# A change to a kernel

A Trainium2 kernel in raw Bass. Each change is traced through the code before it is run; then its result is given, and at the end why.

## The kernel

This version passes the check below. Parts that the changes do not touch are left out, as marked.

~~~python
from contextlib import ExitStack
import numpy as np
import concourse.bass as bass
from concourse import mybir
F32 = mybir.dt.float32
BF16 = mybir.dt.bfloat16
I32 = mybir.dt.int32
U32 = mybir.dt.uint32
U8 = mybir.dt.uint8
ALU = mybir.AluOpType
ACT = mybir.ActivationFunctionType
AX = mybir.AxisListType
P = 128
D = 128
B = 4
S = 256
QT = S // P
# ... lines 18 to 27 left out
    def end(self, name):
        assert self.names[self.turn % len(self.names)] == name, (self.names[self.turn % len(self.names)], name)
        self.turn += 1
        return self.sem, 1
    def done(self, name, turn=0):
        return self.sem, turn * len(self.names) + self.place[name]
# ... lines 34 to 37 left out
def lasting(chip, name, names):
    of = chip.lasting.get(name)
    chip.lasting[name] = Steps(of.sem, names, of.begun + of.turn) if of else Steps(chip.stay.enter_context(chip.nc.semaphore(name)), names)
    return chip.lasting[name]
def fp(handle):
    return handle[tuple(slice(None) for _ in handle.shape)]
def stage_sems(nc, ctx, label):
    return [ctx.enter_context(nc.semaphore(f"{label}_{e}_steps")) for e in ("pe", "dve", "act", "pool")] + \
        [ctx.enter_context(nc.semaphore(f"{label}_loads"))]
# ... lines 47 to 50 left out
        sb = lambda n, s: ctx.enter_context(nc.sbuf_tensor(f"{label}_{n}", s, F32))
        self.y = sb("y", [P, QT, D])
        self.stats = sb("stats", [P, QT, 6])
        self.mv = sb("mv", [P, QT, 2])
        self.rstd = sb("rstd", [P, QT])
def tail_dve(nc, eng, chip, t, dve, pool, turn, addend, residual, seq=None, of=""):
# ... lines 57 to 60 left out
        last = nc.vector.bn_stats(t.stats[:, q, :], t.y[:, q, :])
# ... lines 62 to 65 left out
        last = nc.vector.bn_aggr(t.mv[:, q, :], t.stats[:, q, :])
# ... lines 67 to 69 left out
        last = nc.vector.tensor_scalar(chip.x_tok[:, seq, q, :], t.y[:, q, :], t.mv[:, q, 0:1], t.rstd[:, q:q + 1],
                                       ALU.subtract, ALU.mult)
    last.then_inc(*dve.end("normed" + of))
def tail_pool(nc, eng, chip, t, dve, pool, turn, of=""):
# ... lines 74 to 76 left out
    nc.gpsimd.tensor_tensor(fp(t.rstd), fp(t.rstd), chip.neghalf[:, 0:QT], ALU.pow).then_inc(*pool.end("rstd" + of))
# ... lines 78 to 80 left out
        last = nc.vector.bn_stats(t.stats[:, q, :], t.y[:, q, :])
# ... lines 82 to 86 left out
        last = nc.vector.bn_aggr(t.mv[:, q, :], t.stats[:, q, :])
# ... lines 88 to 91 left out
        last = nc.vector.tensor_scalar(chip.x_tok[:, b, q, :], t.y[:, q, :], t.mv[:, q, 0:1], t.rstd[:, q:q + 1], ALU.subtract, ALU.mult)
# ... lines 93 to 102 left out
class Count:
# ... lines 104 to 106 left out
        self.before, self.by = self.value, by
# ... lines 108 to 111 left out
    def landed(self):
        self.value += 16
        return self.sem, 16
    def of(self, k):
        return self.sem, self.before + self.by * (k + 1)
# ... lines 117 to 121 left out
    def end(self, name):
        assert self.names[self.turn] == name, (self.names[self.turn], name)
        self.turn += 1
        return self.count.one()
    def done(self, name):
        return self.count.of(self.place[name])
def counted(chip, name, by=1):
    if name not in chip.counts:
        chip.counts[name] = Count(chip.stay.enter_context(chip.nc.semaphore(name)))
    return chip.counts[name].begin(by)
def stepped(chip, name, names):
    return Named(counted(chip, name), names)
# ... lines 134 to 136 left out
    def __init__(self, nc, chip, ctx, label, NH, NK, turn_at=None):
        sb = lambda n, s, dt=F32: ctx.enter_context(nc.sbuf_tensor(f"{label}_{n}", s, dt))
# ... lines 139 to 142 left out
        self.last = self.U - 1
# ... lines 144 to 158 left out
        self.headed, self.inverted, self.attended = count("headed"), count("inverted"), count("attended")
# ... lines 160 to 163 left out
        self.slots = (B - 1) * G + self.close_at + 3
# ... lines 165 to 173 left out
        self.order = [self.misc[at] for at in sorted(self.misc)]
# ... lines 175 to 188 left out
    for at in range(0, P, STRIP):
# ... lines 190 to 203 left out
        for at in range(0, P, STRIP):
            eng.dma_start(h.k[at:at + h.hd, :, b, :], k1[at:at + STRIP, i, n * h.NK:(n + 1) * h.NK]).then_inc(*h.heads_in[b].landed())
def strips_shift(sp, h, between=None):
# ... lines 207 to 224 left out
        last = nc.scalar.activation(keys, fp(chip.ones).unsqueeze(1).to_broadcast([P, h.G, 512]), ACT.Copy)
    last.then_inc(*h.padded_k.one())
def strips_pe(nc, eng, chip, h, vhead, v_ready, mask=None, early=None, late=None, ahead={}):
    ps = chip.ps
# ... lines 229 to 309 left out
    for slot in range(h.slots):
        for u in range(h.U):
# ... lines 312 to 327 left out
            if (slot, u) in h.misc:
# ... lines 329 to 332 left out
                kind, b, m = job
# ... lines 334 to 336 left out
def strips_act(nc, eng, chip, h, attT=None):
    ps = chip.ps
    for slot in range(h.slots):
# ... lines 340 to 360 left out
def strips_dve(nc, eng, chip, h, c, heads_of, addend, late=None):
    ps = chip.ps
    def maxima(t, u):
# ... lines 364 to 411 left out
    for slot in range(h.slots):
        for u in range(h.U):
            if h.here(slot):
                maxima(slot, u)
            if (slot, u) in h.misc:
                kind, b, m = h.misc[slot, u]
# ... lines 418 to 429 left out
        h.added, self.stats, self.var = count("added"), count("stats"), count("var")
        self.raised, self.rstd, self.normed = count("raised"), count("rstd"), count("normed")
# ... lines 432 to 438 left out
        last = nc.tensor.transpose(chip.ps[:, MISC, qt * P:(qt + 1) * P], att[:, qt, :], chip.ident[:, :])
# ... lines 440 to 444 left out
        last = nc.tensor.matmul(out, attT[:, b % 2, qt * P:(qt + 1) * P], wo, start=True, stop=bo is None)
# ... lines 446 to 450 left out
        last = nc.tensor.transpose(chip.ps[:, bank, x * P:(x + 1) * P], chip.x_tok[:, PAIR * i + x // QT, x % QT, :], chip.ident[:, :])
# ... lines 452 to 525 left out
def l0_attn(nc, chip):
    with ExitStack() as ctx:
        sb = lambda n, s, dt=F32: ctx.enter_context(nc.sbuf_tensor(f"l0a_{n}", s, dt))
# ... lines 529 to 531 left out
        N = PAIR * S
# ... lines 533 to 538 left out
        ps, w = chip.ps, chip.w
# ... lines 540 to 681 left out
        sb = lambda n, s, dt=F32: ctx.enter_context(nc.sbuf_tensor(f"l3x_{n}", s, dt))
# ... lines 683 to 688 left out
        ps, w = chip.ps, chip.w
# ... lines 690 to 790 left out
        sb = lambda n, s, dt=F32: ctx.enter_context(nc.sbuf_tensor(f"l2a_{n}", s, dt))
        h = Strips(nc, chip, ctx, "l2a", 16, S)
        c = Closing(nc, chip, ctx, "l2a", h)
        pairs, N = range(B // PAIR), PAIR * S
# ... lines 795 to 798 left out
        ps, w = chip.ps, chip.w
# ... lines 800 to 900 left out
def l1_attn(nc, chip):
    with ExitStack() as ctx:
        sb = lambda n, s, dt=F32: ctx.enter_context(nc.sbuf_tensor(f"l1a_{n}", s, dt))
# ... lines 904 to 906 left out
        N = PAIR * S
# ... lines 908 to 917 left out
        ps, w = chip.ps, chip.w
# ... lines 919 to 1091 left out
def l3_attn(nc, chip):
    with ExitStack() as ctx:
        sb = lambda n, s: ctx.enter_context(nc.sbuf_tensor(f"l3a_{n}", s, F32))
        PAIRS, TILES = B // PAIR, PAIR * QT
        N = PAIR * S
        pe_s, dve_s, act_s, pool_s, _ = stage_sems(nc, ctx, "l3a")
        xT, rest = sb("xT", [P, PAIRS, N]), sb("rest", [P, PAIRS, TILES, D])
        low, ex, feature, v = sb("low", [P, PAIRS, 2, N]), sb("ex", [P, PAIRS, 2, N]), sb("feature", [P, PAIRS, 2, N]), sb("v", [P, PAIRS, TILES, D])
        kv, oT, y = sb("kv", [P, PAIRS, PAIR, D]), sb("oT", [P, PAIRS, N]), sb("y", [P, PAIRS, TILES, D])
        stats, mv, rstd = sb("stats", [P, PAIRS, TILES, 6]), sb("mv", [P, PAIRS, TILES, 2]), sb("rstd", [P, PAIRS, TILES])
        ps, w = chip.ps, chip.w
# ... lines 1103 to 1107 left out
        pool = Steps(pool_s, ["rest"] + both("vareps", "rstd"))
        Q, K = 0, 1
# ... lines 1110 to 1194 left out
        def _(eng):
# ... lines 1196 to 1221 left out
            def attended(i):
# ... lines 1223 to 1244 left out
        sb = lambda k, s: ctx.enter_context(nc.sbuf_tensor(f"{label}_{k}", s, F32))
        self.n, self.tiles = n, tiles
        self.m, self.eq, self.best = sb("m", [P, tiles]), sb("eq", [P, tiles, n]), sb("best", [P, tiles])
def pick_steps(p):
    return [p + s for s in ("max", "eq", "cand", "best", "pick")]
# ... lines 1250 to 1280 left out
def l0_ffn(nc, chip):
    E, TILES, AHEAD = 8, B * QT, 3
    with ExitStack() as ctx:
        sb = lambda n, s: ctx.enter_context(nc.sbuf_tensor(f"l0f_{n}", s, F32))
# ... lines 1285 to 1287 left out
        gate, one, two = sb("gate", [P, TILES, E]), sb("one", [P, TILES, E]), sb("two", [P, TILES, E])
        mx, den = sb("mx", [P, TILES]), sb("den", [P, TILES])
        prod = sb("prod", [P, AHEAD, E, D])
        stats, mv, rstd = sb("stats", [P, TILES, 6]), sb("mv", [P, TILES, 2]), sb("rstd", [P, TILES])
        ps, w = chip.ps, chip.w
        each = lambda n, count=TILES: [f"{n}{i}" for i in range(count)]
        order = ["xT0", "xT1", "logits"] + each("experts", AHEAD) + ["gateT0"]
# ... lines 1295 to 1297 left out
        picks = pick_steps("first") + ["rest"] + pick_steps("second")
        closing = {4: ["stats0", "var0"], 5: ["normed0"], 6: ["stats1", "var1"], 7: ["normed1"]}
        order = ["xT0", "gmax", "shift", "den", "rden", "gate"] + picks + ["sel", "kept", "kden", "rkden", "weight"]
# ... lines 1301 to 1306 left out
        logits = ps[:, 6, 0:TILES * E].rearrange("p (t e) -> p t e", e=E)
# ... lines 1308 to 1363 left out
            nc.vector.scalar_tensor_tensor(fp(two), fp(one), -2.0, fp(gate), ALU.mult, ALU.add).then_inc(*dve.end("rest"))
# ... lines 1365 to 1369 left out
            nc.vector.tensor_tensor(fp(gate), fp(gate), fp(one), ALU.mult).then_inc(*dve.end("kept"))
# ... lines 1371 to 1375 left out
            nc.vector.tensor_tensor(fp(gate), fp(gate), wide(den), ALU.mult).then_inc(*dve.end("weight"))
# ... lines 1377 to 1437 left out
def l1_xattn(nc, chip):
    with ExitStack() as ctx:
        sb = lambda n, s: ctx.enter_context(nc.sbuf_tensor(f"l1x_{n}", s, F32))
        pe_s, dve_s, act_s, pool_s, _ = stage_sems(nc, ctx, "l1x")
        xT, qT, rest = sb("xT", [P, B, S]), sb("qT", [P, B, S]), sb("rest", [P, B, QT, D])
# ... lines 1443 to 1445 left out
        y, stats, mv, rstd = sb("y", [P, 2, QT, D]), sb("stats", [P, B, QT, 6]), sb("mv", [P, B, QT, 2]), sb("rstd", [P, B, QT])
        ps, w = chip.ps, chip.w
# ... lines 1448 to 1453 left out
        pool = Steps(pool_s, ["rest"] + [f"{s}{b}" for b in range(B) for s in ("vareps", "rstd")])
# ... lines 1455 to 1507 left out
        def _(eng):
# ... lines 1509 to 1515 left out
            def maxima(b):
# ... lines 1517 to 1648 left out
def l2_xattn(nc, chip):
    with ExitStack() as ctx:
        sb = lambda n, s: ctx.enter_context(nc.sbuf_tensor(f"l2x_{n}", s, F32))
        pe_s, dve_s, act_s, pool_s, _ = stage_sems(nc, ctx, "l2x")
        xT, xw, rest = sb("xT", [P, B, S]), sb("xw", [P, B, S]), sb("rest", [P, B, QT, D])
# ... lines 1654 to 1658 left out
        y, stats, mv, rstd = sb("y", [P, 2, QT, D]), sb("stats", [P, B, QT, 6]), sb("mv", [P, B, QT, 2]), sb("rstd", [P, B, QT])
        ps, w = chip.ps, chip.w
# ... lines 1661 to 1692 left out
        def _(eng):
# ... lines 1694 to 1714 left out
            def attended(b):
# ... lines 1716 to 1841 left out
        def _(eng):
# ... lines 1843 to 1861 left out
            def row(b):
# ... lines 1863 to 1883 left out
            def attended(b):
# ... lines 1885 to 1935 left out
def l0_xattn(nc, chip):
    H, DH, NK = 8, 64, S2 + S
    KT, PAIRS = NK // P, H // 2
    ITEMS, N = PAIRS * QT, B * PAIRS * QT
    with ExitStack() as ctx:
        sb = lambda n, s, dt=F32: ctx.enter_context(nc.sbuf_tensor(f"l0x_{n}", s, dt))
        sem = lambda n: ctx.enter_context(nc.semaphore(f"l0x_{n}"))
        z = sb("z", [P, KT, D])
        zs, zmv, zr = sb("zs", [P, KT, 6]), sb("zmv", [P, KT, 2]), sb("zr", [P, KT])
# ... lines 1945 to 1951 left out
        ys, ymv, yr = sb("ys", [P, QT, 6]), sb("ymv", [P, QT, 2]), sb("yr", [P, QT])
        os, omv, orr = sb("os", [P, QT, 6]), sb("omv", [P, QT, 2]), sb("or", [P, QT])
        ps, w = chip.ps, chip.w
        wq, wkv = w["L0_xattn_w_q"], w["L0_xattn_w_kv"]
        row, masks, rows_set = sem("row"), sem("masks"), sem("rows_set")
# ... lines 1957 to 1964 left out
        kept_s = Steps(sem("kept"), of_b(["kv0", "kv1"] + KINDS))
# ... lines 1966 to 1973 left out
        SET = lambda n: 3 * (n % 2)
# ... lines 1975 to 2015 left out
        def _(eng):
# ... lines 2017 to 2034 left out
            def kept(name, b):
                half = b % 2
# ... lines 2037 to 2051 left out
            def maxima(n):
# ... lines 2053 to 2059 left out
            def attended(n):
# ... lines 2061 to 2180 left out
        def _(eng):
# ... lines 2182 to 2215 left out
            def scores(n):
# ... lines 2217 to 2224 left out
                at, half = SET(n), b % 2
# ... lines 2226 to 2296 left out
    return np.ascontiguousarray(np.concatenate(rows, axis=2).reshape(n * P, -1))
def l2_ffn(nc, chip):
    E, F, T, TILES, N, RING = 8, 512, B * S, B * QT, L2_TILES, 6
    C = F // P
    ROW = 2 * F + C
    with ExitStack() as ctx:
        sb = lambda n, s, dt=F32: ctx.enter_context(nc.sbuf_tensor(f"l2f_{n}", s, dt))
        sem = lambda n: ctx.enter_context(nc.semaphore(f"l2f_{n}"))
        t, k = [Tail(nc, ctx, f"l2f{i}") for i in range(B)], Pick(nc, ctx, "l2f", E, TILES)
        xT = sb("xT", [P, T])
        logits, one = sb("logits", [P, TILES, E]), sb("one", [P, TILES, E])
        oneT = sb("oneT", [E, T])
        offs, at = sb("offs", [P, TILES + 1, E]), sb("at", [P, TILES, E])
        over, tiles = sb("over", [P, E, E]), sb("tiles", [P, E])
        below, first = sb("below", [P, E, E]), sb("first", [P, E])
        slot, sent = sb("slot", [P, TILES]), sb("sent", [P, TILES], U32)
        begun, expert, wanted = sb("begun", [P, N, E]), sb("expert", [P, N]), sb("wanted", [P, N], U32)
        wr = sb("wr", [P, RING, ROW])
        xg, xgT = sb("xg", [P, N, D]), sb("xgT", [P, 2, 4 * P])
        hT, yg = sb("hT", [P, 2, F]), sb("yg", [P, N, D])
        back, kept = sb("back", [P, TILES, D]), sb("kept", [P, TILES, D])
        xs = nc.dram_tensor("l2f_xs", [N * P, D], F32, kind="Internal").ap()
        ys = nc.dram_tensor("l2f_ys", [N * P, D], F32, kind="Internal").ap()
        ps, w = chip.ps, chip.w
        emptied, scattered, stored = [counted(chip, f"slots_{s}", 16) for s in ("emptied", "scattered", "stored")]
        weights_in = [counted(chip, f"l2f_weights{n}", 16) for n in range(RING)]
        rows_in = [counted(chip, f"tile_in{g}", 16) for g in range(len(L2_GROUPS))]
        gathered = [counted(chip, f"gathered{b}", 16) for b in range(B)]
        gpe = lasting(chip, "scores", ["xT0", "xT1", "logits", "counts", "oneT", "b2"])
        gdve = lasting(chip, "maxima", ["xT0", "logits"] + pick_steps("top") + [f"off{i}" for i in range(TILES + 1)]
                       + ["over", "tiles", "below", "first", "moved", "pos", "mine", "slot", "sent", "begun", "expert", "wanted", "kept"])
        gact = lasting(chip, "weights_kept", ["xT1", "oneT"] + [f"xgT{g}" for g in range(len(L2_GROUPS))])
# ... lines 2329 to 2333 left out
        ract, rdve = lasting(chip, "weights", [f"r{j}" for j in range(N)]), lasting(chip, "attended", [f"r{j}" for j in range(N)])
        ydve = lasting(chip, "inverses", [f"y{g}" for g in range(len(L2_GROUPS))])
        dve = Steps(sem("tail_dve"), [n for b in range(B) for n in [f"sum{b}", f"stats{b}", f"var{b}"] + [f"normed{b - 1}"][:b]] + [f"normed{B - 1}"])
        pool = Steps(sem("tail_pool"), [f"{name}{b}" for b in range(B) for name in TAIL_POOL])
        h_bank = lambda j, half: (2 + j % 2, (4, 7)[j % 2])[half]
# ... lines 2339 to 2345 stand in the diff
                    .then_inc(*rows_in[g].landed())
            for g, group in enumerate(L2_GROUPS):
                sp.wait_ge(*ydve.done(f"y{g}"))
                sp.dma_start(ys[group.start * P:group.stop * P, :].rearrange("(i p) d -> p i d", p=P), yg[:, group.start:group.stop, :])\
                    .then_inc(*stored.landed())
        @block.gpsimd
        def _(eng):
            def scatter(q):
                nc.gpsimd.indirect_dma_start(xs, bass.IndirectOffsetOnAxis(ap=sent[:, q:q + 1], axis=0), chip.x_tok[:, q // QT, q % QT, :], None)\
                    .then_inc(*scattered.landed())
            def weights(j):
                if j >= RING:
                    eng.wait_ge(*mpe.done(f"y{j - RING}"))
                nc.gpsimd.indirect_dma_start(wr[:, j % RING, :], None, chip.a["L2_ffn_rows"], bass.IndirectOffsetOnAxis(ap=wanted[:, j:j + 1], axis=0))\
                    .then_inc(*weights_in[j % RING].landed())
            eng.wait_ge(*emptied.of(0))
            eng.wait_ge(*gdve.done("sent"))
# ... lines 2363 to 2370 left out
            eng.wait_ge(*stored.of(len(L2_GROUPS) - 1))
            for q in range(TILES):
                nc.gpsimd.indirect_dma_start(back[:, q, :], None, ys, bass.IndirectOffsetOnAxis(ap=sent[:, q:q + 1], axis=0))\
                    .then_inc(*gathered[q // QT].landed())
# ... lines 2375 to 2377 left out
        def _(eng):
# ... lines 2379 to 2381 left out
            eng.wait_ge(*gpe.done("logits"))
            nc.vector.tensor_tensor(fp(logits), ps[:, 7, 0:TILES * E].rearrange("p (t e) -> p t e", e=E),
                                    w["L2_ffn_bg"].unsqueeze(1).to_broadcast([P, TILES, E]), ALU.add).then_inc(*gdve.end("logits"))
            eng.wait_ge(*gdve.done("logits"))
# ... lines 2386 to 2401 left out
            nc.vector.tensor_reduce(fp(first), fp(below), AX.X, ALU.add).then_inc(*gdve.end("first"))
            eng.wait_ge(*gdve.done("first"))
# ... lines 2404 to 2406 left out
            nc.vector.tensor_tensor(fp(at), ps[:, 7, TILES * E:2 * TILES * E].rearrange("p (i e) -> p i e", e=E), fp(at), ALU.add)\
                .then_inc(*gdve.end("pos"))
            eng.wait_ge(*gdve.done("pos"))
            nc.vector.tensor_tensor(fp(at), fp(at), fp(one), ALU.mult).then_inc(*gdve.end("mine"))
            eng.wait_ge(*gdve.done("mine"))
            nc.vector.tensor_reduce(fp(slot), fp(at), AX.X, ALU.add).then_inc(*gdve.end("slot"))
            eng.wait_ge(*gdve.done("slot"))
            nc.vector.tensor_copy(fp(sent), fp(slot)).then_inc(*gdve.end("sent"))
# ... lines 2415 to 2419 left out
            nc.vector.tensor_scalar(fp(wanted), fp(expert), float(P), tops[:, 72 + N:73 + N], ALU.mult, ALU.add).then_inc(*gdve.end("wanted"))
            for j in range(N):
# ... lines 2422 to 2427 left out
                last.then_inc(*rdve.end(f"r{j}"))
# ... lines 2429 to 2448 left out
        def _(eng):
# ... lines 2450 to 2460 left out
            for j in range(N):
# ... lines 2462 to 2467 left out
                last.then_inc(*ract.end(f"r{j}"))
# ... lines 2469 to 2471 left out
        def _(eng):
            for half in range(2):
# ... lines 2474 to 2476 left out
                last.then_inc(*gpe.end(f"xT{half}"))
# ... lines 2478 to 2483 left out
            last.then_inc(*gpe.end("logits"))
# ... lines 2485 to 2498 left out
            def inner(j):
                if j == 0:
                    eng.wait_ge(*gdve.done("pos"))
# ... lines 2502 to 2504 left out
                if j >= 2:
                    eng.wait_ge(*ract.done(f"r{j - 2}"))
                    eng.wait_ge(*rdve.done(f"r{j - 2}"))
# ... lines 2508 to 2511 left out
            def outer(j):
# ... lines 2513 to 2515 left out
                eng.wait_ge(*ract.done(f"r{j}"))
                eng.wait_ge(*rdve.done(f"r{j}"))
# ... lines 2518 to 2536 left out
L3_CAPACITY = -(-5 * B * S * 2 // (4 * 7))
L3_SLOTS = -(-L3_CAPACITY // P) * P
def l3_ffn(nc, chip):
    E, F, T, TILES = 7, 512, B * S, B * QT
    C, K, N = F // P, L3_SLOTS // P, L3_SLOTS
# ... lines 2542 to 2548 stand in the diff
        m1, ex, den = sb("m1", [P, TILES]), sb("ex", [P, TILES]), sb("den", [P, TILES])
        picks, gates = sb("picks", [P, 2 * TILES, E]), sb("gates", [P, 2, TILES])
# ... lines 2551 to 2576 stand in the diff
        first = lambda r: 2 * C + (r - 1) * C
        names = []
        for g, (r, c, half) in enumerate(work):
            names += [f"ab{g}"] + ([f"acc{g - 2}"] if 2 <= g < first(1) + 2 else []) + ([f"y{r - 1}_{c - 1}"] if r > 1 and c else [])
        names += [f"y{E}_{i}" for i in range(K)]
# ... lines 2582 to 2588 stand in the diff
        written = sem("written")
        wide = lambda g: 512 if work[g][0] == 0 else N
        a = chip.a
# ... lines 2592 to 2611 stand in the diff
            sp.wait_ge(*bdve.done("normed_last"))
            sp.dma_start(batch(B - 1, 1), chip.x_tok[:, B - 1:B, :, :]).then_inc(written, 16)
            sp.wait_ge(written, 32)
        @block.gpsimd
        def _(eng):
            eng.wait_ge(*rdve.done("var"))
            nc.gpsimd.tensor_tensor(fp(zr), zmv[:, :, 1], chip.eps[:, 0:TILES], ALU.add).then_inc(*rpool.end("eps"))
            eng.wait_ge(*rpool.done("eps"))
            nc.gpsimd.tensor_tensor(fp(zr), fp(zr), chip.neghalf[:, 0:TILES], ALU.pow).then_inc(*rpool.end("rstd"))
            nc.gpsimd.memset(fp(run), 0.0).then_inc(*rpool.end("runs"))
            eng.wait_ge(*emptied.of(0))
# ... lines 2623 to 2636 stand in the diff
                nc.gpsimd.tensor_tensor(yroot[:, part], ymv[:, part, 1], chip.eps[:, part], ALU.add).then_inc(*bpool.end("eps" + which))
                eng.wait_ge(*bpool.done("eps" + which))
                nc.gpsimd.tensor_tensor(yroot[:, part], yroot[:, part], chip.neghalf[:, part], ALU.pow).then_inc(*bpool.end("rstd" + which))
        @block.vector
        def _(eng):
            def mixed(g):
                eng.wait_ge(*mact.done(f"silu{g}"))
                r, c, half = work[g]
                if r > 2:
                    eng.wait_ge(*mpe.done(f"y{r - 2}_{K - 1}"))
                elif r == 0 and g >= 2:
# ... lines 2648 to 2653 stand in the diff
            last.then_inc(*rdve.end("stats"))
            eng.wait_ge(*rdve.done("stats"))
# ... lines 2656 to 2664 stand in the diff
            eng.wait_ge(*rpe.done("logits"))
            nc.vector.tensor_copy(fp(lg), ps[:, 4, 0:TILES * E].rearrange("p (t e) -> p t e", e=E)).then_inc(*rdve.end("logits"))
            eng.wait_ge(*rdve.done("logits"))
            one, second = picks[:, 0:TILES, :], picks[:, TILES:2 * TILES, :]
            pick_first(nc, eng, chip, k, rdve, 0, "first", fp(lg), one)
            nc.vector.tensor_copy(fp(m1), fp(k.m)).then_inc(*rdve.end("m1"))
            eng.wait_ge(*rdve.done("m1"))
            nc.vector.scalar_tensor_tensor(fp(two), one, MASKED, fp(lg), ALU.mult, ALU.add).then_inc(*rdve.end("rest"))
            eng.wait_ge(*rdve.done("rest"))
            pick_first(nc, eng, chip, k, rdve, 0, "second", fp(two), second)
            nc.vector.tensor_tensor(fp(ex), fp(k.m), fp(m1), ALU.subtract).then_inc(*rdve.end("gap"))
            def placed(s):
# ... lines 2677 to 2679 left out
                a0, a1 = run[:, 0, s, :, :], run[:, 1, s, :, :]
                eng.wait_ge(*cpe.done(f"counts{s}"))
                eng.wait_ge(*rpool.done("runs"))
                nc.vector.tensor_copy(a0[:, n + 1:2 * n + 1, :], ps[:, bank, S:S + n * E].rearrange("p (i e) -> p i e", e=E)).then_inc(*cdve.end(f"run{s}"))
                for src, dst, step, before, name in ((a0, a1, 1, "run", "two"), (a1, a0, 2, "two", "four"), (a0, a1, 4, "four", "eight")):
                    eng.wait_ge(*cdve.done(f"{before}{s}"))
                    nc.vector.tensor_tensor(dst[:, n:2 * n + 1, :], src[:, n:2 * n + 1, :], src[:, n - step:2 * n + 1 - step, :], ALU.add)\
                        .then_inc(*cdve.end(f"{name}{s}"))
                eng.wait_ge(*cdve.done(f"eight{s}"))
                nc.vector.tensor_tensor(offs[:, at, :], ps[:, bank, 0:n * E].rearrange("p (i e) -> p i e", e=E), a1[:, n:2 * n, :], ALU.add)\
                    .then_inc(*cdve.end(f"pos{s}"))
                eng.wait_ge(*cdve.done(f"pos{s}"))
                if s:
                    nc.vector.tensor_tensor(offs[:, at, :], offs[:, at, :], run[:, 1, 0, 2 * n:2 * n + 1, :].to_broadcast([P, n, E]), ALU.add)\
                        .then_inc(*cdve.end("based1"))
                    eng.wait_ge(*cdve.done("based1"))
                nc.vector.scalar_tensor_tensor(keep[:, at, :], offs[:, at, :], float(L3_CAPACITY), picks[:, at, :], ALU.is_lt, ALU.mult)\
                    .then_inc(*cdve.end(f"keep{s}"))
                eng.wait_ge(*cdve.done(f"keep{s}"))
                nc.vector.scalar_tensor_tensor(offs[:, at, :], offs[:, at, :], float(L3_CAPACITY - 1), w["c_slots"][:, 0:E].unsqueeze(1)
                                               .to_broadcast([P, n, E]), ALU.min, ALU.add).then_inc(*cdve.end(f"row{s}"))
                eng.wait_ge(*cdve.done(f"row{s}"))
                nc.vector.tensor_tensor(offs[:, at, :], offs[:, at, :], picks[:, at, :], ALU.mult).then_inc(*cdve.end(f"mine{s}"))
                eng.wait_ge(*cdve.done(f"mine{s}"))
# ... lines 2704 to 2710 stand in the diff
                eng.wait_ge(*cdve.done(f"away{s}"))
                nc.vector.tensor_scalar(sent[:, at], away[:, at], w["c_slots"][:, E:E + 1], None, ALU.add).then_inc(*cdve.end(f"sent{s}"))
            placed(0)
            mixed(0)
            placed(1)
            mixed(1)
            mixed(2)
            eng.wait_ge(*ract.done("exp"))
            nc.vector.tensor_scalar(fp(den), fp(ex), 1.0, None, ALU.add).then_inc(*rdve.end("den"))
            eng.wait_ge(*rdve.done("den"))
            nc.vector.reciprocal(gates[:, 0, :], fp(den)).then_inc(*rdve.end("gate1"))
            eng.wait_ge(*rdve.done("gate1"))
            nc.vector.tensor_tensor(gates[:, 1, :], fp(ex), gates[:, 0, :], ALU.mult).then_inc(*rdve.end("gates"))
            eng.wait_ge(*rdve.done("gates"))
            nc.vector.tensor_tensor(fp(weight), fp(kept), fp(gates).rearrange("p s t -> p (s t)"), ALU.mult).then_inc(*cdve.end("weight"))
            for g in range(3, n):
                mixed(g)
            nc.vector.tensor_tensor(fp(kepty), ps[:, 6:8, :].rearrange("p a (t d) -> p (a t) d", d=D), x_tiles, ALU.add).then_inc(*bdve.end("kept"))
            eng.wait_ge(*cdve.done("weight"))
# ... lines 2730 to 2742 stand in the diff
                for q in tiles:
                    last = nc.vector.bn_stats(ystats[:, q, :], mixedy[:, q, :])
                last.then_inc(*bdve.end(f"stats{b}"))
                eng.wait_ge(*bdve.done(f"stats{b}"))
                nc.vector.memset(chip.scratch[:, 0:1], 0.0)
# ... lines 2748 to 2750 left out
            for which, part in (("", range(0, TILES - QT)), ("_last", range(TILES - QT, TILES))):
                eng.wait_ge(*bpool.done("rstd" + which))
                for q in part:
                    last = nc.vector.tensor_scalar(x_tiles[:, q, :], mixedy[:, q, :], ymv[:, q, 0:1], yroot[:, q:q + 1], ALU.subtract, ALU.mult)
                last.then_inc(*bdve.end("normed" + which))
        @block.scalar
        def _(eng):
            def rows(r):
                eng.wait_ge(*mpe.done(f"y{r}_{K - 1}"))
                nc.scalar.activation(yg[:, r - 1, :], ps[:, 5, 0:K * D], ACT.Copy).then_inc(*yact.end(f"y{r}"))
            def turned(r):
                eng.wait_ge(*tpe.done(f"xT{r}"))
                nc.scalar.activation(hx[:, r % 2, :], ps[:, 4, 0:N], ACT.Identity, bias=w["L3_ffn_ln_b"], scale=w["L3_ffn_ln_g"])\
# ... lines 2764 to 2769 stand in the diff
                if r == 1 and c == 0:
                    turned(1)
                eng.wait_ge(*mpe.done(f"ab{g}"))
                if g >= 2:
                    eng.wait_ge(*mdve.done(f"mid{g - 2}"))
# ... lines 2775 to 2779 left out
            rows(E)
        @block.tensor
        def _(eng):
            for half in range(2):
                nc.tensor.matmul(ps[:, 6 + half, :], chip.zeros[0:1, 0:P], chip.ones[0:1, 0:512], start=True, stop=False)
# ... lines 2785 to 2791 stand in the diff
                    eng.wait_ge(*rdve.done("hT0"))
                if q == 4:
                    eng.wait_ge(*ract.done("hT1"))
                last = nc.tensor.matmul(ps[:, 4, q * E:(q + 1) * E], hT[:, q * P:(q + 1) * P], w["L3_ffn_Wr"], start=True, stop=True)
            last.then_inc(*rpe.end("logits"))
            for s, pick in enumerate(("firstpick", "secondpick")):
                eng.wait_ge(*rdve.done(pick))
                if s == 0:
                    eng.wait_ge(*ract.done("hT1"))
                flat = picks[:, s * TILES:(s + 1) * TILES, :].rearrange("p i e -> p (i e)")
                nc.tensor.matmul(ps[:, (5, 4)[s], 0:TILES * E], w["c_before"], flat, start=True, stop=True)
                nc.tensor.matmul(ps[:, (5, 4)[s], S:S + TILES * E], chip.ones[:, 0:P], flat, start=True, stop=True).then_inc(*cpe.end(f"counts{s}"))
            def turn(r):
                eng.wait_ge(*loaded[r].of(3))
                if r == 1:
                    eng.wait_ge(*cdve.done("pos1"))
# ... lines 2808 to 2814 stand in the diff
                if g == 0:
                    eng.wait_ge(*loaded[0].of(2))
                if r and c == 0:
                    eng.wait_ge(*tact.done(f"hx{r}"))
                if g >= 2:
                    eng.wait_ge(*mdve.done(f"mid{g - 2}"))
                moving = hx[:, r % 2, :] if r else hT[:, half * 512:(half + 1) * 512]
                nc.tensor.matmul(ps[:, g % 2, 0:wide(g)], w1[:, r, c * P:(c + 1) * P], moving, start=True, stop=True)
                nc.tensor.matmul(ps[:, 2 + g % 2, 0:wide(g)], w3[:, r, c * P:(c + 1) * P], moving, start=True, stop=True).then_inc(*mpe.end(f"ab{g}"))
            def outer(g):
                r, c, half = work[g]
                eng.wait_ge(*mdve.done(f"mid{g}"))
                for i in range(512 // P):
                    last = nc.tensor.matmul(ps[:, 6 + half, i * D:(i + 1) * D], mid[:, g % 2, i * P:(i + 1) * P], w2[:, 0, c, :],
                                            start=False, stop=c == C - 1 and i == 512 // P - 1)
                last.then_inc(*mpe.end(f"acc{g}"))
            def rows(r, i):
                if i == 0:
                    eng.wait_ge(*mdve.done(f"mid{first(r) + C - 1}"))
                if r == 1:
                    eng.wait_ge(*cdve.done("pos0"))
                elif i == 0:
                    eng.wait_ge(*yact.done(f"y{r - 1}"))
# ... lines 2838 to 2841 left out
            for g, (r, c, half) in enumerate(work):
                if g == first(1):
                    eng.wait_ge(*cdve.done("pos1"))
# ... lines 2845 to 2855 left out
FFN_LAYERS, FFN_HEADS, FFN_DH, FFN_IN = 6, 16, 64, 341
# ... lines 2857 to 2860 left out
def l1_ffn_constants():
    f = np.float32
    half = np.arange(0, FFN_DH, 2, dtype=f)
# ... lines 2864 to 2988 left out
FED = {"y1": (3, 1), "mean": (3, 1), "var": (2, 1), "spread": (2, 1), "gate0": (4, 0), "gate1": (5, 0), "gate2": (5, 1),
# ... lines 2990 to 2998 left out
def fed(chip, name, n=P):
    bank, half = FED[name]
    return chip.ps[0:n, bank, half * S:(half + 1) * S]
def l1_ffn_layers(nc, chip, f):
    H, DH, L = FFN_HEADS, FFN_DH, FFN_LAYERS
    with ExitStack() as ctx:
# ... lines 3005 to 3020 left out
        sem = lambda n: ctx.enter_context(nc.semaphore(f"l1fb_{n}"))
# ... lines 3022 to 3101 left out
def l1_ffn_run(eng, plan, lead, step):
    def body(u):
        for name in plan:
            kind = name.rstrip("0123456789'")
# ... lines 3106 to 3130 left out
def l1_ffn_dve(nc, eng, chip, f, w):
# ... lines 3132 to 3166 left out
    def maxima(x, c):
# ... lines 3168 to 3173 left out
    def attended(x, c):
# ... lines 3175 to 3212 left out
def l1_ffn_act(nc, eng, chip, f, w):
# ... lines 3214 to 3237 left out
    def kept(x, c):
# ... lines 3239 to 3274 left out
def l1_ffn_pe(nc, eng, chip, f, w):
# ... lines 3276 to 3356 left out
    def weights_turned(x, c):
# ... lines 3358 to 3372 left out
        last.then_inc(*w.T.end(f"T{c}"))
    def attended(x):
        now = x.past(-1)
        eng.wait_ge(*w.kept.done(f"c{BEHIND - 1}", now.t))
# ... lines 3377 to 3401 left out
    def gates(x):
# ... lines 3403 to 3408 left out
        if now.real or now.past(1).real:
            eng.wait_ge(*w.kept.done("c0", now.t))
# ... lines 3411 to 3420 left out
    def out(x):
# ... lines 3422 to 3424 left out
        for i, (at, n) in enumerate(FFN_CHUNKS):
            last = nc.tensor.matmul(fed(chip, "y2"), w.w2[0:n, i, :], w.g[0:n, i, :], start=(i == 0), stop=(i == 2))
        last.then_inc(*w.feed.end("y2"))
    l1_ffn_run(eng, PE_PLAN, {"p": PROJECT, "t": PROJECT, "y": FEED, "mean": FEED, "var": FEED, "spread": FEED, "gate": FEED, "value": FEED},
               {"p": lambda x, u: (projected if u < QK else odd_window)(x, u), "t": turn, "G": values_ready, "B": band, "V": values, "S": scores,
                "T": weights_turned, "y": lambda x, n: attended(x) if n == 1 else out(x), "mean": mean, "var": variance, "spread": spread,
                "gate": gates, "value": chunk_values})
def constants():
    f = np.float32
    pos, feat = np.arange(S, dtype=f)[:, None], np.arange(D)
    freq = (f(1) / np.power(f(0.0001), f(2) * np.arange(2, dtype=f) / f(4)).astype(f)).astype(f)
    ang = (pos * freq[(feat % 4) // 2][None, :]).astype(f)
    sign = np.where(feat % 2 == 0, f(-1), f(1))[None, :]
    turn = np.stack([np.cos(ang), np.sin(ang) * sign]).astype(f)
    by_strip = np.arange(D).reshape(8, STRIPS, 4).transpose(1, 2, 0).reshape(D)
    rope = np.stack([turn * f(0.5), turn])[:, :, :, by_strip].transpose(3, 0, 1, 2)
    heads = (np.arange(P)[:, None] // 8 == np.arange(16)[None, :]).astype(f)
    token, key = np.arange(S)[:, None], np.arange(SEEN)[None, :] + np.arange(S)[:, None] // EDGE * EDGE - EDGE
    band = np.where((key >= 0) & (key <= token) & (key >= token - EDGE), f(0), f(MASKED))
    band = np.ascontiguousarray(band.reshape(QT, P, SEEN).transpose(1, 0, 2))
    lower = (np.arange(8)[None, :] < np.arange(8)[:, None]).astype(f).reshape(1, 64)
# ... lines 3446 to 3452 stand in the diff
LAYER_1 = ("l1_attn", "l1_xattn")
def program(nc, a, out, stages):
    with ExitStack() as ctx:
        sb = lambda n, s, dt=F32: ctx.enter_context(nc.sbuf_tensor(n, s, dt))
        chip = Chip()
        chip.out = out
        chip.a, chip.nc, chip.stay, chip.counts, chip.lasting = a, nc, ctx, {}, {}
        chip.ps = ctx.enter_context(nc.psum_tensor("ps", [P, 8, 512], F32))
        chip.x_tok = sb("x_tok", [P, B, QT, D])
        chip.ctx_tok = sb("ctx_tok", [P, B, CT, D])
        chip.ctxT = sb("ctxT", [P, B, S2])
# ... lines 3464 to 3470 stand in the diff
            (fp(chip.ident), a["c_ident"]),
            (fp(chip.x_tok), a["x"].rearrange("b (t p) d -> p b t d", p=P)),
            (fp(chip.ctx_tok), a["ctx_1024"].rearrange("b (t p) d -> p b t d", p=P)),
        ]
        chip.turned_weights, chip.later_loads = [], []
# ... lines 3476 to 3550 left out
~~~

## The check

Each version is built for the chip and then run in the instruction-level simulator with its race detector on. The run must end, and the outputs must be finite and agree with the reference within bounds. A version can fail by a data race, a semaphore race, a deadlock, NaN or inf, wrong values, a read of memory that it has not written, or a refusal by the build. The simulator fills memory that was never written with NaN and refuses most reads of bytes that still belong to an earlier tile.

## Change 1, to the kernel above

~~~diff
--- before.py
+++ after.py
@@ -2339,7 +2339,7 @@
         block = ctx.enter_context(nc.Block())
         @block.sync
         def _(sp):
-            sp.dma_start(xs.rearrange("(i p) d -> p i d", p=P), chip.zeros[:, :].unsqueeze(1).to_broadcast([P, N, D])).then_inc(*emptied.landed())
+            sp.dma_start(xs.rearrange("(i p) d -> p i d", p=P), chip.zeros[:, 0:D].unsqueeze(1).to_broadcast([P, N, D])).then_inc(*emptied.landed())
             sp.wait_ge(*scattered.of(TILES - 1))
             for g, group in enumerate(L2_GROUPS):
                 sp.dma_start(xg[:, group.start:group.stop, :], xs[group.start * P:group.stop * P, :].rearrange("(i p) d -> p i d", p=P))\
@@ -2542,7 +2542,8 @@
     with ExitStack() as ctx:
         sb = lambda n, s, dt=F32: ctx.enter_context(nc.sbuf_tensor(f"l3f_{n}", s, dt))
         k = Pick(nc, ctx, "l3f", E, TILES)
-        z = sb("z", [P, TILES, D])
+        z, written_to = sb("z", [P, 2, TILES, D + 1]), sb("written_to", [P, E, K], U32)
+        unfilled = sb("unfilled", [P, E, K])
         zs, zmv, zr = sb("zs", [P, TILES, 6]), sb("zmv", [P, TILES, 2]), sb("zr", [P, TILES])
         hT = sb("hT", [P, T])
         lg, two = sb("lg", [P, TILES, E]), sb("two", [P, TILES, E])
@@ -2551,26 +2552,28 @@
         offs, keep = sb("offs", [P, 2 * TILES, E]), sb("keep", [P, 2 * TILES, E])
         run = sb("run", [P, 2, 2, 2 * TILES + 1, E])
         slot, kept, weight = sb("slot", [P, 2 * TILES]), sb("kept", [P, 2 * TILES]), sb("weight", [P, 2 * TILES])
-        away, sent, home = sb("away", [P, 2 * TILES]), sb("sent", [P, 2 * TILES], U32), sb("home", [P, 2 * TILES], U32)
+        away, sent = sb("away", [P, 2 * TILES]), sb("sent", [P, 2 * TILES], U32)
         w1, w3, w2 = sb("w1", [P, E + 1, F]), sb("w3", [P, E + 1, F]), sb("w2", [P, E + 1, C, D])
-        xg, yg = sb("xg", [P, E, K, D]), sb("yg", [P, E, K * D])
+        xg, yg = sb("xg", [P, E, K, D + 1]), sb("yg", [P, E, K * D])
         hx = sb("hx", [P, 2, N])
         act1, mid, midx = sb("act1", [P, 2, 512]), sb("mid", [P, 2, 512]), sb("midx", [P, 2, C, N])
-        back, kepty, mixedy = sb("back", [P, 2 * TILES, D]), sb("kepty", [P, TILES, D]), sb("mixedy", [P, TILES, D])
+        back, kepty, mixedy = sb("back", [P, 2, TILES, D]), sb("kepty", [P, TILES, D]), sb("mixedy", [P, TILES, D])
         ystats, ymv, yroot = sb("ystats", [P, TILES, 6]), sb("ymv", [P, TILES, 2]), sb("yroot", [P, TILES])
-        xs = nc.dram_tensor("l3f_xs", [E * N, D], F32, kind="Internal").ap()
-        ys = nc.dram_tensor("l3f_ys", [E * N, D], F32, kind="Internal").ap()
+        xs = nc.dram_tensor("l3f_xs", [E * N, D + 1], F32, kind="Internal").ap()
+        ys = nc.dram_tensor("l3f_ys", [1 + 2 * T, D], F32, kind="Internal").ap()
+        ys_tiles = ys[1:1 + 2 * T, :].rearrange("(s i p) d -> p s i d", s=2, p=P)
         ps, w = chip.ps, chip.w
         sem = lambda n: ctx.enter_context(nc.semaphore(f"l3f_{n}"))
         loaded = [counted(chip, f"tile_in{r}", 16) for r in range(E + 1)]
-        emptied, scattered, stored = [counted(chip, f"slots_{s}", 16) for s in ("emptied", "scattered", "stored")]
-        gathered = [counted(chip, f"gathered{b}", 16) for b in range(B)]
+        emptied, scattered, cleared = [counted(chip, f"slots_{s}", 16) for s in ("emptied", "scattered", "stored")]
+        returned = loaded[1:1 + B]
+        sent_home = counted(chip, "gathered0", 16)
         rpe = lasting(chip, "scores", ["zT0", "zT1", "logits"])
-        rdve = lasting(chip, "maxima", ["stats", "var", "z", "hT0", "logits"] + pick_steps("first") + ["m1", "rest"]
+        rdve = lasting(chip, "maxima", ["stats", "var", "numbers", "z", "hT0", "logits"] + pick_steps("first") + ["m1", "rest"]
                        + pick_steps("second") + ["gap", "den", "gate1", "gates"])
-        ract, rpool = stepped(chip, "first_act", ["hT1", "exp"]), stepped(chip, "first_pool", ["eps", "rstd", "runs"])
+        ract, rpool = stepped(chip, "first_act", ["hT1", "twice", "exp"]), stepped(chip, "first_pool", ["eps", "rstd", "runs"])
         cpe = stepped(chip, "first_pe", ["counts0", "counts1"])
-        places = ["run", "two", "four", "eight", "pos", "keep", "row", "mine", "slot", "kept", "home", "away", "sent"]
+        places = ["run", "two", "four", "eight", "pos", "keep", "row", "mine", "slot", "kept", "away", "sent"]
         cdve = stepped(chip, "first_dve", [f"{s}0" for s in places] + [f"{s}1" for s in places[:5] + ["based"] + places[5:]] + ["weight"])
         work = [(0, c, half) for c in range(C) for half in range(2)] + [(r, c, 0) for r in range(1, E + 1) for c in range(C)]
         n = len(work)
@@ -2582,7 +2585,7 @@
         mpe = Steps(sem("main_pe"), names)
         tpe, tact = lasting(chip, "turned", [f"xT{r}" for r in range(1, E + 1)]), lasting(chip, "weights_kept", [f"hx{r}" for r in range(1, E + 1)])
         yact = Steps(sem("rows_act"), [f"y{r}" for r in range(1, E + 1)])
-        mdve = lasting(chip, "attended", [f"mid{g}" for g in range(n)])
+        mdve = lasting(chip, "attended", [m for g, (r, c, half) in enumerate(work) for m in [f"mid{g}"] + ([f"unfilled{r}", f"written_to{r}"] if r and c == 1 else [])])
         mact = lasting(chip, "weights", [f"silu{g}" for g in range(n)])
         bdve = stepped(chip, "closing_added", ["kept"] + [f"{s}{b}" for b in range(B) for s in ("one", "both", "stats", "var")] + ["normed", "normed_last"])
         bpool = stepped(chip, "closing_rstd", ["eps", "rstd", "eps_last", "rstd_last"])
@@ -2592,20 +2595,22 @@
         block = ctx.enter_context(nc.Block())
         @block.sync
         def _(sp):
-            sp.dma_start(xs.rearrange("(i p) d -> p i d", p=P), chip.zeros[:, :].unsqueeze(1).to_broadcast([P, E * K, D]))\
+            sp.dma_start(xs.rearrange("(i p) d -> p i d", p=P), chip.zeros[:, :].unsqueeze(1).to_broadcast([P, E * K, D + 1]))\
                 .then_inc(*emptied.landed())
             for r in range(E + 1):
                 one_of = lambda m: a[f"L3_ffn_{m}"][r - 1, :, :] if r else a[f"L3_ffn_{m}s"]
                 sp.dma_start(w1[:, r, :], one_of("W1")).then_inc(*loaded[r].landed())
                 sp.dma_start(w3[:, r, :], one_of("W3")).then_inc(*loaded[r].landed())
                 sp.dma_start(w2[:, r, :, :], one_of("W2").rearrange("(c p) d -> p c d", p=P)).then_inc(*loaded[r].landed())
+            for s in range(2):
+                sp.dma_start(ys_tiles[:, s, :, :], chip.zeros[:, 0:D].unsqueeze(1).to_broadcast([P, TILES, D])).then_inc(*cleared.landed())
             sp.wait_ge(*scattered.of(2 * TILES - 1))
             for r in range(1, E + 1):
                 sp.dma_start(xg[:, r - 1, :, :], xs[(r - 1) * N:r * N, :].rearrange("(i p) d -> p i d", p=P)).then_inc(*loaded[r].landed())
-            for r in range(1, E + 1):
-                sp.wait_ge(*yact.done(f"y{r}"))
-                sp.dma_start(ys[(r - 1) * N:r * N, :].rearrange("(i p) d -> p i d", p=P),
-                             yg[:, r - 1, :].rearrange("p (i d) -> p i d", d=D)).then_inc(*stored.landed())
+            sp.wait_ge(*sent_home.of(E * K - 1))
+            for b in range(B):
+                for s in range(2):
+                    sp.dma_start(back[:, s, b * QT:(b + 1) * QT, :], ys_tiles[:, s, b * QT:(b + 1) * QT, :]).then_inc(*returned[b].landed())
             batch = lambda b, n: chip.out[b:b + n, :, :].rearrange("b (t p) d -> p b t d", p=P)
             sp.wait_ge(*bdve.done("normed"))
             sp.dma_start(batch(0, B - 1), chip.x_tok[:, 0:B - 1, :, :]).then_inc(written, 16)
@@ -2623,14 +2628,19 @@
             for i in range(2 * TILES):
                 if i % TILES == 0:
                     eng.wait_ge(*cdve.done(f"sent{i // TILES}"))
-                nc.gpsimd.indirect_dma_start(xs, bass.IndirectOffsetOnAxis(ap=sent[:, i:i + 1], axis=0), z[:, i % TILES, :], None,
+                if i == TILES:
+                    eng.wait_ge(*ract.done("twice"))
+                nc.gpsimd.indirect_dma_start(xs, bass.IndirectOffsetOnAxis(ap=sent[:, i:i + 1], axis=0), z[:, i // TILES, i % TILES, :], None,
                                                 bounds_check=E * N - 1, oob_is_err=False)\
                     .then_inc(*scattered.landed())
-            eng.wait_ge(*stored.of(E - 1))
-            for q in range(TILES):
-                for i in (q, TILES + q):
-                    nc.gpsimd.indirect_dma_start(back[:, i, :], None, ys, bass.IndirectOffsetOnAxis(ap=home[:, i:i + 1], axis=0))\
-                        .then_inc(*gathered[q // QT].landed())
+            eng.wait_ge(*cleared.of(1))
+            for r in range(1, E + 1):
+                eng.wait_ge(*mdve.done(f"written_to{r}"))
+                eng.wait_ge(*yact.done(f"y{r}"))
+                for i in range(K):
+                    nc.gpsimd.indirect_dma_start(ys, bass.IndirectOffsetOnAxis(ap=written_to[:, r - 1, i:i + 1], axis=0),
+                                                 yg[:, r - 1, i * D:(i + 1) * D], None, bounds_check=2 * T, oob_is_err=False)\
+                        .then_inc(*sent_home.landed())
             early, late = slice(0, TILES - QT), slice(TILES - QT, TILES)
             for part, which in ((early, ""), (late, "_last")):
                 eng.wait_ge(*bdve.done(f"var{(part.stop - 1) // QT}"))
@@ -2648,6 +2658,13 @@
                     eng.wait_ge(*mpe.done(f"acc{g - 2}"))
                 nc.vector.tensor_tensor(midx[:, r % 2, c, :] if r else mid[:, g % 2, :], ps[:, 2 + g % 2, 0:wide(g)], act1[:, g % 2, 0:wide(g)], ALU.mult)\
                     .then_inc(*mdve.end(f"mid{g}"))
+                if r and c == 1:
+                    eng.wait_ge(*loaded[r].of(3))
+                    nc.vector.tensor_scalar(unfilled[:, r - 1, :], xg[:, r - 1, :, D], 0.0, float(1 + 2 * T), ALU.is_equal, ALU.mult)\
+                        .then_inc(*mdve.end(f"unfilled{r}"))
+                    eng.wait_ge(*mdve.done(f"unfilled{r}"))
+                    nc.vector.tensor_tensor(written_to[:, r - 1, :], unfilled[:, r - 1, :], xg[:, r - 1, :, D], ALU.add)\
+                        .then_inc(*mdve.end(f"written_to{r}"))
             x_tiles = fp(chip.x_tok).rearrange("p b t d -> p (b t) d")
             for q in range(TILES):
                 last = nc.vector.bn_stats(zs[:, q, :], x_tiles[:, q, :])
@@ -2656,9 +2673,10 @@
             for q in range(TILES):
                 last = nc.vector.bn_aggr(zmv[:, q, :], zs[:, q, :])
             last.then_inc(*rdve.end("var"))
+            nc.vector.tensor_copy(z[:, :, :, D], w["c_slots"][:, E + 1:E + 1 + 2 * TILES].rearrange("p (s i) -> p s i", s=2)).then_inc(*rdve.end("numbers"))
             eng.wait_ge(*rpool.done("rstd"))
             for q in range(TILES):
-                last = nc.vector.tensor_scalar(z[:, q, :], x_tiles[:, q, :], zmv[:, q, 0:1], zr[:, q:q + 1], ALU.subtract, ALU.mult)
+                last = nc.vector.tensor_scalar(z[:, 0, q, 0:D], x_tiles[:, q, :], zmv[:, q, 0:1], zr[:, q:q + 1], ALU.subtract, ALU.mult)
             last.then_inc(*rdve.end("z"))
             eng.wait_ge(*rpe.done("zT0"))
             nc.vector.tensor_scalar(hT[:, 0:512], ps[:, 4, :], w["L3_ffn_ln_g"], w["L3_ffn_ln_b"], ALU.mult, ALU.add).then_inc(*rdve.end("hT0"))
@@ -2704,7 +2722,6 @@
                 nc.vector.tensor_reduce(slot[:, at], offs[:, at, :], AX.X, ALU.add).then_inc(*cdve.end(f"slot{s}"))
                 nc.vector.tensor_reduce(kept[:, at], keep[:, at, :], AX.X, ALU.add).then_inc(*cdve.end(f"kept{s}"))
                 eng.wait_ge(*cdve.done(f"slot{s}"))
-                nc.vector.tensor_copy(home[:, at], slot[:, at]).then_inc(*cdve.end(f"home{s}"))
                 eng.wait_ge(*cdve.done(f"kept{s}"))
                 nc.vector.scalar_tensor_tensor(away[:, at], slot[:, at], w["c_slots"][:, E:E + 1], kept[:, at], ALU.subtract, ALU.mult)\
                     .then_inc(*cdve.end(f"away{s}"))
@@ -2730,13 +2747,13 @@
             eng.wait_ge(*bdve.done("kept"))
             for b in range(B):
                 tiles = range(b * QT, b * QT + QT)
-                eng.wait_ge(*gathered[b].of(2 * QT - 1))
+                eng.wait_ge(*returned[b].of(5))
                 for q in tiles:
-                    last = nc.vector.scalar_tensor_tensor(mixedy[:, q, :], back[:, q, :], weight[:, q:q + 1], kepty[:, q, :], ALU.mult, ALU.add)
+                    last = nc.vector.scalar_tensor_tensor(mixedy[:, q, :], back[:, 0, q, :], weight[:, q:q + 1], kepty[:, q, :], ALU.mult, ALU.add)
                 last.then_inc(*bdve.end(f"one{b}"))
                 eng.wait_ge(*bdve.done(f"one{b}"))
                 for q in tiles:
-                    last = nc.vector.scalar_tensor_tensor(mixedy[:, q, :], back[:, TILES + q, :], weight[:, TILES + q:TILES + q + 1],
+                    last = nc.vector.scalar_tensor_tensor(mixedy[:, q, :], back[:, 1, q, :], weight[:, TILES + q:TILES + q + 1],
                                                           mixedy[:, q, :], ALU.mult, ALU.add)
                 last.then_inc(*bdve.end(f"both{b}"))
                 eng.wait_ge(*bdve.done(f"both{b}"))
@@ -2764,6 +2781,7 @@
                     .then_inc(*tact.end(f"hx{r}"))
             eng.wait_ge(*rpe.done("zT1"))
             nc.scalar.activation(hT[:, 512:T], ps[:, 5, :], ACT.Identity, bias=w["L3_ffn_ln_b"], scale=w["L3_ffn_ln_g"]).then_inc(*ract.end("hT1"))
+            nc.scalar.activation(z[:, 1, :, 0:D], z[:, 0, :, 0:D], ACT.Copy).then_inc(*ract.end("twice"))
             eng.wait_ge(*rdve.done("gap"))
             nc.scalar.activation(fp(ex), fp(ex), ACT.Exp).then_inc(*ract.end("exp"))
             for g, (r, c, half) in enumerate(work):
@@ -2785,7 +2803,7 @@
             eng.wait_ge(*rdve.done("z"))
             for half in range(2):
                 for q in range(4):
-                    last = nc.tensor.transpose(ps[:, 4 + half, q * P:(q + 1) * P], z[:, 4 * half + q, :], chip.ident[:, :])
+                    last = nc.tensor.transpose(ps[:, 4 + half, q * P:(q + 1) * P], z[:, 0, 4 * half + q, 0:D], chip.ident[:, :])
                 last.then_inc(*rpe.end(f"zT{half}"))
             for q in range(TILES):
                 if q == 0:
@@ -2808,7 +2826,7 @@
                 if r > 1:
                     eng.wait_ge(*tact.done(f"hx{r - 1}"))
                 for i in range(K):
-                    last = nc.tensor.transpose(ps[:, 4, i * P:(i + 1) * P], xg[:, r - 1, i, :], chip.ident[:, :])
+                    last = nc.tensor.transpose(ps[:, 4, i * P:(i + 1) * P], xg[:, r - 1, i, 0:D], chip.ident[:, :])
                 last.then_inc(*tpe.end(f"xT{r}"))
             def inner(g):
                 r, c, half = work[g]
@@ -3446,7 +3464,8 @@
     tops = np.concatenate([lower, P * np.arange(8, dtype=f)[None], np.arange(L2_TILES, dtype=f)[None]], axis=1)
     tops = np.concatenate([np.tile(tops, (P, 1)), np.arange(P, dtype=f)[:, None] - P], axis=1)
     before = (np.arange(P)[:, None] < np.arange(P)[None, :]).astype(f)
-    slots = np.concatenate([np.tile(np.arange(7, dtype=f) * L3_SLOTS, (P, 1)), 7 * L3_SLOTS + np.arange(P, dtype=f)[:, None]], axis=1)
+    slots = np.concatenate([np.tile(np.arange(7, dtype=f) * L3_SLOTS, (P, 1)), 7 * L3_SLOTS + np.arange(P, dtype=f)[:, None],
+                            P * np.arange(2 * B * QT, dtype=f)[None, :] + np.arange(P, dtype=f)[:, None] + 1], axis=1)
     return {"c_ident": np.eye(P, dtype=f), "c_slots": np.ascontiguousarray(slots), "c_rope": np.ascontiguousarray(rope), "c_heads": heads,
             "c_band": band, "c_tops": np.ascontiguousarray(tops), "c_before": before, "c_rank": np.tile(np.arange(8, 0, -1, dtype=f), (P, 1)),
             **l1_ffn_constants()}
@@ -3464,7 +3483,7 @@
         chip.ident, chip.ident_b = sb("ident", [P, P]), sb("ident_b", [P, P], BF16)
         chip.ones = sb("ones", [P, 512])
         chip.neghalf, chip.eps = sb("neghalf", [P, S]), sb("eps", [P, 8])
-        chip.zeros = sb("zeros", [P, P])
+        chip.zeros = sb("zeros", [P, P + 1])
         chip.scratch = sb("scratch", [P, 8])
         chip.w = {}
         chip.initial_loads = [
~~~

### Trace

1. Hunks in order.
 - l2_ffn: the zero source for `xs` becomes `chip.zeros[:, 0:D]`.
 - Allocation: `z` becomes [P,2,8,129]; `written_to` (U32) and `unfilled` are [P,7,3]; `home` goes; `xg` rows are 129 wide; `back` is [P,2,8,128]; `xs` is [2688,129]; `ys` is [2049,128] with view `ys_tiles`.
 - Semaphores: `cleared` on slots_stored, `returned = loaded[1:5]`, `sent_home` on gathered0. Step lists gain "numbers", "twice", `unfilled{r}` and `written_to{r}`, and lose "home".
 - sync: wider clear of `xs`, two clears of `ys`, a wait on `sent_home`, eight loads into `back`.
 - gpsimd: scatter from `z[:, i // TILES, ...]`, then 21 scatters into `ys`.
 - vector: two ops in `mixed` at c == 1, the "numbers" copy, `z[:, 0, q, 0:D]`, new `back` indices.
 - scalar: copy "twice". tensor: transposes take `0:D`.
 - constants: `c_slots` grows from 8 to 24 columns. `chip.zeros` becomes [P,129].

2. Constants. L3_CAPACITY = ceil(10240/28) = 366, L3_SLOTS = 384, so K = 3, N = 384, E*N = 2688, T = 1024. C = 4, `first(1)` = 8, and `work` has 8 + 28 = 36 entries.

3. Do row numbers and `ys_tiles` agree? Column E+1+j of `c_slots` holds 128*j + p + 1. With j = 8s+i this runs 1 to 2048. `ys[1:2049]` under "(s i p) d" puts (s,i,p) at row 1 + 1024s + 128i + p, which is the same number. First: s=0,i=0,p=0 gives 1. Middle: s=1,i=0,p=0 gives 1025. Last: s=1,i=7,p=127 gives 2048. They agree.

4. Empty slots. `xs` is cleared over 129 columns, so the id of an unfilled slot is 0. `unfilled` = (0 == 0)*2049 = 2049, and `written_to` = 2049 + 0 = 2049, above `bounds_check=2 * T` = 2048, so it is dropped. A filled slot gives 0 + id, in 1..2048. All values are far below 2^24, hence exact in fp32 and in the U32 output. Destination rows are unique, since each (token, pick) has at most one slot. The skill's warning about repeated scatter indices is therefore not met.

5. Tokens over capacity: kept = 0 gives sent = 2688 + p, dropped by `E * N - 1`. Their `ys` rows stay at the zeros of the clear, and their weight is 0. Row 0 of `ys` is never written and never read. No NaN arises there.

6. `z` writers and readers. "numbers" writes column D of both halves, and the `z` step writes `z[:, 0, q, 0:D]`: disjoint bytes on one queue. `rdve.end` order is stats, var, numbers, z, matching the list. "twice" reads `z[:, 0, :, 0:D]` after `rpe.done("zT1")`; the tensor queue waited for `rdve.done("z")`, which counts numbers too. It writes `z[:, 1, :, 0:D]`, never column D. Scatters 0..7 follow "sent0", which the vector queue reaches only after `rdve.done("logits")`. Scatters 8..15 also follow `ract.done("twice")`. The list ["hT1","twice","exp"] matches the issue order.

7. Removed "home". Both `places` and the emitted copy lose it. `places[:5]` still ends with "pos", so "based1" sits right. The waits on slot and kept before `away` remain.

8. mdve order. For g = 8 (r=1,c=0): mid8. For g = 9: mid9, unfilled1, written_to1. For g = 10: mid10. Last r: g = 33 gives mid33, unfilled7, written_to7. `mixed` emits exactly this. Waits elsewhere go by name, so they shift together. The read of `unfilled` follows its own wait, as the skill's VectorE page requires of a same-engine read after write.

9. Could `eng.wait_ge(*loaded[r].of(3))` in `mixed` hang? It follows `silu{g}`, which needs `ab{g}`, thus `hx{r}`, thus `xT{r}`, whose `turn(r)` waited for the same value. It is already met. The `xg` load needs 16 scatters, which need "sent1" and "twice"; `placed(1)` precedes `mixed(1)`, while r >= 1 starts at g = 8. No cycle appears.

10. Semaphore reuse: can `back` landings satisfy `loaded[r].of(3)` early? loaded[1] gets w1, w3, w2 (48), `xg` (64), then two `back` loads (96). The `back` loads follow `sent_home.of(20)`, i.e. 21 landings. Those follow `written_to{r}` and `y{r}` for every r, which lie after the vector and tensor waits for 64. `returned[b].of(5)` needs all six, 96 above `before`. The skill's DMA page says only the full count means landed; each wait asks for the full total. `cleared.of(1)` needs both clears.

11. Order on `ys`. The gpsimd queue waits for `cleared.of(1)` before its first scatter; the sync queue reads after all 21 landed. Clear, scatter and load are chained by completion counts rather than by queue position. The 21 scatters are unordered among themselves, but their rows are distinct, as is also true of the 16 into `xs`.

12. `yg` and indices. `rows(r)` on scalar writes `yg[:, r-1, :]` and increments `y{r}`, which gpsimd awaits. Slot i*128+p of r is partition p, tile i both in `xg` and in `yg[:, r-1, i*D:(i+1)*D]`, with index `written_to[:, r-1, i:i+1]`. The lines of tensor `rows` that place tile i in bank 5 are left out and unchanged.

13. Closing wait cycle? Sync waits for `sent_home`; gpsimd waits for y7 and written_to7; vector reaches `returned` only after `for g in range(3, n)`. gpsimd then waits for "var", fed by vector after `returned`. All run forward. `back[:, 0, q]` pairs with weight q, `back[:, 1, q]` with 8+q, and batch b covers tiles 2b and 2b+1 in both loads.

14. Shapes. The `xs` clear is [128,21,129] on both sides. The tensor transposes read contiguous 128 columns. `z[:, :, :, D]` is [P,2,8], as is the rearranged `c_slots[:, 8:24]`. `xg[:, r-1, :, D]` is [P,3]. All new compute operands lie in SBUF.

15. Space: `z` goes from 4096 to 8256 bytes per partition; with `xg` +84, the two new tiles +168, `c_slots` +64, `zeros` +4 and `home` -64, the growth is about 4.4 KB. The whole total cannot be formed from the printed lines; the l3f tiles come to about 130 KB.

16. Left out: the fill of `chip.zeros` and the allocation of `w["c_slots"]`. Column 128 of zeros and columns 8..23 of `c_slots` depend on them. No printed line shows a fixed width, and nothing is decided from them.

17. Weighing. No fault was found in counts, ids, bounds or ordering. The riskiest new access is the read of `ys_tiles` into `back`, closed by `sp.wait_ge(*sent_home.of(E * K - 1))` together with gpsimd's `cleared.of(1)`. The second is the shared `tile_in` semaphore, closed by the chain in step 10. The forecast is that the version passes, with residual risk in the unseen fill, allocation and space total.

Verdict before the run: it passes the check (chance of passing: 84 in 100).

### Result

The version passed the check. It also gave the right result on a Trainium2 chip.

## Why change 1 passed

A near version failed with a data race:

~~~text
RaceCondition: Single-core race (core 0)
WRITE(l3f_ys) without proper synchronization with prior op WRITE(l3f_ys) that updates gathered0 to 48, but this WRITE only waited on gathered0 >= 32. Both are SDMA packets (numbered per (queue, engine) ring, over the whole run, in the order their producers registered them): prior is packets on SWDGE queue 0 (qPoolDynamic) engines 0,1,2,3,4,5,6,7,8,9,10,11,12,13,14,15 (#47 on engine 0); current is packets on SWDGE queue 0 (qPoolDynamic) engines 0,1,2,3,4,5,6,7,8,9,10,11,12,13,14,15 (#48 on engine 0): the two DMAs spray these bytes over their engines differently (or the simulator does not know w [cut]
[cut]
~~~

From that version to this one:

~~~diff
--- before.py
+++ after.py
@@ -2544,4 +2544,5 @@
         k = Pick(nc, ctx, "l3f", E, TILES)
         z, written_to = sb("z", [P, 2, TILES, D + 1]), sb("written_to", [P, E, K], U32)
+        unfilled = sb("unfilled", [P, E, K])
         zs, zmv, zr = sb("zs", [P, TILES, 6]), sb("zmv", [P, TILES, 2]), sb("zr", [P, TILES])
         hT = sb("hT", [P, T])
@@ -2585,5 +2586,5 @@
         tpe, tact = lasting(chip, "turned", [f"xT{r}" for r in range(1, E + 1)]), lasting(chip, "weights_kept", [f"hx{r}" for r in range(1, E + 1)])
         yact = Steps(sem("rows_act"), [f"y{r}" for r in range(1, E + 1)])
-        mdve = lasting(chip, "attended", [m for g, (r, c, half) in enumerate(work) for m in [f"mid{g}"] + [f"written_to{r}"][:r and c == 1]])
+        mdve = lasting(chip, "attended", [m for g, (r, c, half) in enumerate(work) for m in [f"mid{g}"] + ([f"unfilled{r}", f"written_to{r}"] if r and c == 1 else [])])
         mact = lasting(chip, "weights", [f"silu{g}" for g in range(n)])
         bdve = stepped(chip, "closing_added", ["kept"] + [f"{s}{b}" for b in range(B) for s in ("one", "both", "stats", "var")] + ["normed", "normed_last"])
@@ -2639,5 +2640,6 @@
                 for i in range(K):
                     nc.gpsimd.indirect_dma_start(ys, bass.IndirectOffsetOnAxis(ap=written_to[:, r - 1, i:i + 1], axis=0),
-                                                 yg[:, r - 1, i * D:(i + 1) * D], None).then_inc(*sent_home.landed())
+                                                 yg[:, r - 1, i * D:(i + 1) * D], None, bounds_check=2 * T, oob_is_err=False)\
+                        .then_inc(*sent_home.landed())
             early, late = slice(0, TILES - QT), slice(TILES - QT, TILES)
             for part, which in ((early, ""), (late, "_last")):
@@ -2659,5 +2661,9 @@
                 if r and c == 1:
                     eng.wait_ge(*loaded[r].of(3))
-                    nc.vector.tensor_copy(written_to[:, r - 1, :], xg[:, r - 1, :, D]).then_inc(*mdve.end(f"written_to{r}"))
+                    nc.vector.tensor_scalar(unfilled[:, r - 1, :], xg[:, r - 1, :, D], 0.0, float(1 + 2 * T), ALU.is_equal, ALU.mult)\
+                        .then_inc(*mdve.end(f"unfilled{r}"))
+                    eng.wait_ge(*mdve.done(f"unfilled{r}"))
+                    nc.vector.tensor_tensor(written_to[:, r - 1, :], unfilled[:, r - 1, :], xg[:, r - 1, :, D], ALU.add)\
+                        .then_inc(*mdve.end(f"written_to{r}"))
             x_tiles = fp(chip.x_tok).rearrange("p b t d -> p (b t) d")
             for q in range(TILES):
~~~

The easiest place to break is the scatter home into `ys`. `xs` is cleared over all 129 columns, so an unfilled slot returns id 0. The `ALU.is_equal, ALU.mult` step turns 0 into 2049, and the add leaves 2049 + 0, above `bounds_check=2 * T` = 2048. With `oob_is_err=False` the row is dropped. A filled slot keeps its id, from 1 to 2048, and each id belongs to one token and pick. So no two of the 21 scatters write the same row, and they need no order among themselves.

The near version copied the id straight into `written_to` and had no bound, so every unfilled slot wrote row 0 of `ys`. The message reports two `l3f_ys` writes on the Pool queue, the earlier raising gathered0 to 48, the later having waited only for 32. If only the printed `l2_ffn` gathers came before, 2 × 16 = 32, the pair is likely the first two scatters home.

The rule comes from the skill page on DMA: two DMAs through one engine or queue are not ordered, and only the completion semaphore orders them. `ys_tiles` starts at row 1, so row 0 is never read: the near race would likely not change an output on a chip (not run).

The trace in hindsight. The forecast was right. Step 4 decided it, with step 11: id 0 becomes 2049 and is dropped, leaving distinct rows for unordered scatters. Recounted: capacity 366, 36 work entries, 24 columns in `c_slots`, 64 then 96 on a `tile_in` semaphore, and growth of 4416 bytes. Step 17 named the read of `ys_tiles` as the riskiest access, though the near version failed one stage earlier, in the scatters. Step 12 rested partly on the left-out body of tensor `rows`, and step 16 left the fill of `chip.zeros` and the allocation of `w["c_slots"]` open. The pass settles those and the space total of step 15, and the chip run also gave the right result.

To carry over. When a gather is replaced by scatters from fixed slots, find the index that an empty slot carries and check that it is dropped by the bound. If all empty slots share one legal row, unordered DMAs write the same bytes even when nothing reads them.
